# Start-up of the dense phase: first token load, first weight loads, and an early ScalarE square root

A Trainium2 kernel in raw Bass, reviewed for correctness before it was run.

## The reference

~~~python
import numpy as np
import jax
import jax.numpy as jnp
def _softmax(x, axis=-1):
    return jax.nn.softmax(x, axis=axis)
def _gelu(x):
    return jax.nn.gelu(x, approximate=True)
def _silu(x):
    return jax.nn.silu(x)
def _sigmoid(x):
    return jax.nn.sigmoid(x)
def _layernorm(x, axis=-1, eps=1e-05):
    m = jnp.mean(x, axis=axis, keepdims=True)
    v = jnp.var(x, axis=axis, keepdims=True)
    return (x - m) / jnp.sqrt(v + eps)
def _scatter_add(tgt, idx, src, axis=0):
    return tgt.at[idx].add(src)
def _segment_sum(src, seg, n):
    return jax.ops.segment_sum(src, seg, n)
kernel_name = 'mk_prb_d1_jaxref_r8_2254c7'
def setup_inputs(seed: int=0):
    np.random.seed(seed)
    _w = jnp.asarray
    def _L0_attn_setup():
        import jax, jax.numpy as jnp
        import numpy as np
        B, S, H = (1, 256, 512)
        NH = 32
        QK_NOPE, QK_ROPE, V_DIM = (128, 64, 128)
        Q_LORA, KV_LORA = (192, 64)
        EPS = 1e-06
        def _rms_norm(x, w):
            return x * jax.lax.rsqrt(jnp.mean(x * x, axis=-1, keepdims=True) + EPS) * w
        def _rope_cos_sin(seqlen, dim):
            freqs = 1.0 / 10000.0 ** (jnp.arange(0, dim, 2, dtype=jnp.float32) / dim)
            t = jnp.arange(seqlen, dtype=jnp.float32)
            ang = jnp.outer(t, freqs)
            return (jnp.cos(ang), jnp.sin(ang))
        def _apply_rope(x, cos, sin):
            x1 = x[..., 0::2]
            x2 = x[..., 1::2]
            r1 = x1 * cos - x2 * sin
            r2 = x1 * sin + x2 * cos
            return jnp.stack([r1, r2], axis=-1).reshape(x.shape)
        key = jax.random.key(seed)
        ks = jax.random.split(key, 7)
        s = 0.02
        return {'x': jax.random.normal(ks[0], (B, S, H), jnp.float32), 'wq_a': jax.random.normal(ks[1], (Q_LORA, H), jnp.float32) * s, 'q_norm_w': jnp.ones((Q_LORA,), jnp.float32), 'wq_b': jax.random.normal(ks[2], (NH * (QK_NOPE + QK_ROPE), Q_LORA), jnp.float32) * s, 'wkv_a': jax.random.normal(ks[3], (KV_LORA + QK_ROPE, H), jnp.float32) * s, 'kv_norm_w': jnp.ones((KV_LORA,), jnp.float32), 'wkv_b': jax.random.normal(ks[4], (NH * (QK_NOPE + V_DIM), KV_LORA), jnp.float32) * s, 'wo': jax.random.normal(ks[5], (H, NH * V_DIM), jnp.float32) * s}
    _L0_attn_in = _L0_attn_setup()
    def _L0_ffn_setup():
        import jax, jax.numpy as jnp
        import numpy as np
        M = 512
        K = 512
        def _make_2to4_mask(key, shape):
            scores = jax.random.normal(key, shape)
            g = scores.reshape(shape[0], shape[1] // 4, 4)
            rank = jnp.argsort(jnp.argsort(-jnp.abs(g), axis=-1), axis=-1)
            return (rank < 2).reshape(shape).astype(jnp.float32)
        key = jax.random.key(seed)
        k_x, k_w12, k_b12, k_w3, k_b3, k_m = jax.random.split(key, 6)
        x = jax.random.normal(k_x, (4, 256, K), dtype=jnp.float32)
        w12_dense = jax.random.normal(k_w12, (2 * M, K), dtype=jnp.float32) * (1.0 / np.sqrt(K))
        mask12 = _make_2to4_mask(k_m, (2 * M, K))
        w12 = w12_dense * mask12
        b12 = jax.random.normal(k_b12, (2 * M,), dtype=jnp.float32) * 0.01
        w3 = jax.random.normal(k_w3, (M, M), dtype=jnp.float32) * (1.0 / np.sqrt(M))
        b3 = jax.random.normal(k_b3, (M,), dtype=jnp.float32) * 0.01
        return {'x': x, 'w12': w12, 'b12': b12, 'w3': w3, 'b3': b3}
    _L0_ffn_in = _L0_ffn_setup()
    _d = {'L0_attn_x': _L0_attn_in['x'], 'L0_attn_wq_a': _L0_attn_in['wq_a'], 'L0_attn_q_norm_w': _L0_attn_in['q_norm_w'], 'L0_attn_wq_b': _L0_attn_in['wq_b'], 'L0_attn_wkv_a': _L0_attn_in['wkv_a'], 'L0_attn_kv_norm_w': _L0_attn_in['kv_norm_w'], 'L0_attn_wkv_b': _L0_attn_in['wkv_b'], 'L0_attn_wo': _L0_attn_in['wo'], 'L0_ffn_w12': _L0_ffn_in['w12'], 'L0_ffn_b12': _L0_ffn_in['b12'], 'L0_ffn_w3': _L0_ffn_in['w3'], 'L0_ffn_b3': _L0_ffn_in['b3']}
    _x0 = _d['L0_attn_x']
    _d['L0_attn_x'] = jax.random.normal(jax.random.fold_in(jax.random.key(seed), 1), (2, 1024, 512), dtype=_x0.dtype)
    del _x0
    return _d
def reference(L0_attn_x, L0_attn_wq_a, L0_attn_q_norm_w, L0_attn_wq_b, L0_attn_wkv_a, L0_attn_kv_norm_w, L0_attn_wkv_b, L0_attn_wo, L0_ffn_w12, L0_ffn_b12, L0_ffn_w3, L0_ffn_b3):
    def _L0_attn_ref(x, wq_a, q_norm_w, wq_b, wkv_a, kv_norm_w, wkv_b, wo):
        import jax, jax.numpy as jnp
        import numpy as np
        B, S, H = (1, 256, 512)
        NH = 32
        QK_NOPE, QK_ROPE, V_DIM = (128, 64, 128)
        Q_LORA, KV_LORA = (192, 64)
        EPS = 1e-06
        def _rms_norm(x, w):
            return x * jax.lax.rsqrt(jnp.mean(x * x, axis=-1, keepdims=True) + EPS) * w
        def _rope_cos_sin(seqlen, dim):
            freqs = 1.0 / 10000.0 ** (jnp.arange(0, dim, 2, dtype=jnp.float32) / dim)
            t = jnp.arange(seqlen, dtype=jnp.float32)
            ang = jnp.outer(t, freqs)
            return (jnp.cos(ang), jnp.sin(ang))
        def _apply_rope(x, cos, sin):
            x1 = x[..., 0::2]
            x2 = x[..., 1::2]
            r1 = x1 * cos - x2 * sin
            r2 = x1 * sin + x2 * cos
            return jnp.stack([r1, r2], axis=-1).reshape(x.shape)
        b, s, _ = x.shape
        cos, sin = _rope_cos_sin(s, QK_ROPE)
        q = _rms_norm(x @ wq_a.T, q_norm_w) @ wq_b.T
        q = q.reshape(b, s, NH, QK_NOPE + QK_ROPE)
        q_nope, q_pe = (q[..., :QK_NOPE], q[..., QK_NOPE:])
        q_pe = _apply_rope(q_pe, cos[None, :, None, :], sin[None, :, None, :])
        kv = x @ wkv_a.T
        kv_c, k_pe = (kv[..., :KV_LORA], kv[..., KV_LORA:])
        k_pe = _apply_rope(k_pe, cos[None, :, :], sin[None, :, :])
        kv_up = _rms_norm(kv_c, kv_norm_w) @ wkv_b.T
        kv_up = kv_up.reshape(b, s, NH, QK_NOPE + V_DIM)
        k_nope, v = (kv_up[..., :QK_NOPE], kv_up[..., QK_NOPE:])
        scale = 1.0 / jnp.sqrt(jnp.float32(QK_NOPE + QK_ROPE))
        scores = (jnp.einsum('bshd,bthd->bhst', q_nope, k_nope) + jnp.einsum('bshd,btd->bhst', q_pe, k_pe)) * scale
        causal = jnp.tril(jnp.ones((s, s), bool))
        scores = jnp.where(causal[None, None], scores, jnp.finfo(scores.dtype).min)
        probs = jax.nn.softmax(scores, axis=-1)
        out = jnp.einsum('bhst,bthd->bshd', probs, v).reshape(b, s, NH * V_DIM)
        return out @ wo.T
    def _L0_ffn_ref(x, w12, b12, w3, b3):
        import jax, jax.numpy as jnp
        import numpy as np
        M = 512
        K = 512
        def _make_2to4_mask(key, shape):
            scores = jax.random.normal(key, shape)
            g = scores.reshape(shape[0], shape[1] // 4, 4)
            rank = jnp.argsort(jnp.argsort(-jnp.abs(g), axis=-1), axis=-1)
            return (rank < 2).reshape(shape).astype(jnp.float32)
        x12 = jnp.einsum('bsk,mk->bsm', x, w12) + b12
        x1, x2 = jnp.split(x12, 2, axis=-1)
        x4 = jax.nn.silu(x1) * x2
        return jnp.einsum('bsm,nm->bsn', x4, w3) + b3
    x = L0_attn_x
    xn = _layernorm(x, axis=-1)
    x = x + _L0_attn_ref(xn, L0_attn_wq_a, L0_attn_q_norm_w, L0_attn_wq_b, L0_attn_wkv_a, L0_attn_kv_norm_w, L0_attn_wkv_b, L0_attn_wo) + _L0_ffn_ref(xn, L0_ffn_w12, L0_ffn_b12, L0_ffn_w3, L0_ffn_b3)
    return x
_drawn_inputs = setup_inputs
def setup_inputs(seed=0):
    import zlib
    import numpy as np
    out = dict(_drawn_inputs(seed))
    spreads = {'L0_attn_q_norm_w': (1.0, 0.6), 'L0_attn_kv_norm_w': (1.0, 0.6)}
    factors = {'L0_attn_wq_a': 8.0,
     'L0_attn_wq_b': 8.0,
     'L0_attn_wkv_a': 3.233,
     'L0_attn_wkv_b': 3.196,
     'L0_attn_wo': 3.264,
     'L0_ffn_b12': 8.0,
     'L0_ffn_b3': 6.118}
    for name, (base, spread) in spreads.items():
        noise = np.random.default_rng([zlib.crc32(name.encode()), seed]).standard_normal(out[name].shape)
        drawn = base * np.exp(spread * noise) if base else spread * noise
        out[name] = jnp.asarray(drawn.astype(out[name].dtype))
    for name, factor in factors.items():
        out[name] = (out[name] * factor).astype(out[name].dtype)
    return out
~~~

## The kernel before

This version passed the check below.

Parts that the change does not touch are left out, as marked.

~~~python
import numpy as np
from contextlib import ExitStack
import concourse.bass as bass
from concourse import mybir
from concourse.alu_op_type import AluOpType as ALU
ACT = mybir.ActivationFunctionType
AX = mybir.AxisListType
F32 = mybir.dt.float32
F32R = mybir.dt.float32r
F16 = mybir.dt.float16
BF16 = mybir.dt.bfloat16
P = 128
B, S, H = 2, 1024, 512
NH, NOPE, ROPE, VD = 32, 128, 64, 128
QL, KVL = 192, 64
FF = 512
TOK = B * S
NT = TOK // P
ST = S // P
KH = H // P
LAT = QL + KVL + ROPE
PAIRS = NH // 2
SCALE = 1.0 / float(np.sqrt(np.float32(NOPE + ROPE)))
LN_EPS, RMS_EPS = 1e-5, 1e-6
LAT_SPAN, ROPE_SPAN, LEN_EPS = 8.0, 256.0, 1e-30
O_SPAN, W_SPAN = 4096.0, 32768.0
ds = bass.ds
def dense(nc, io, scr, res):
    lat_hi, lat_lo, key_hi, key_lo, ch, cl, q_scale = (
        res[n] for n in ("lat_hi", "lat_lo", "key_hi", "key_lo", "ch", "cl", "q_scale"))
    TC = 4
    NCH = NT // TC
    MT = FF // P
    with ExitStack() as ctx:
        sb = lambda n, s, d: ctx.enter_context(nc.sbuf_tensor(n + "_sb", s, d))
        sem = lambda n: ctx.enter_context(nc.semaphore(n))
        banks = [ctx.enter_context(nc.psum_tensor(f"bank{i}", [P, 512], F32)) for i in range(8)]
        w12h, w12l = sb("w12h", [P, KH, 2 * FF], F32R), sb("w12l", [P, KH, 2 * FF], F32R)
        w3h, w3l = sb("w3h", [P, MT, H], F32R), sb("w3l", [P, MT, H], F32R)
        wlh, wll = sb("wlh", [P, KH, LAT], F32R), sb("wll", [P, KH, LAT], F32R)
        ident = sb("ident", [P, P], F32)
        b12 = sb("b12", [P, 2 * MT], F32)
        b3 = sb("b3", [P, H], F32)
        cos, sin = sb("cos_tok", [P, ST, ROPE // 2], F32), sb("sin_tok", [P, ST, ROPE // 2], F32)
        wcol = sb("wcol", [P, 4], F32)
        scl = sb("scl", [P, 4], F32)
        rope_sq, rope_len, rope_inv = sb("rope_sq", [P, 1], F32), sb("rope_len", [P, 1], F32), sb("rope_inv", [P, 1], F32)
        eps = sb("eps", [P, 3], F32)
        x, xn = sb("x", [P, TC, H], F32), sb("xn", [P, TC, H], F32)
        y = sb("y", [P, TC, H], F32)
        stage = y[:].rearrange("p t c -> p (t c)").rearrange("p (j c) -> p j c", j=2)
        st6, mv = sb("st6", [P, TC, 6], F32), sb("mv", [P, TC, 2], F32)
        fence = sb("fence", [P, 1], F32)
        sd, rsd = sb("sd", [P, TC], F32), sb("rsd", [P, TC], F32)
        xh, xl = sb("xh", [P, KH, TC * P], F32R), sb("xl", [P, KH, TC * P], F32R)
        lat = sb("lat", [P, TC, LAT], F32)
        junk = sb("junk", [P, TC, QL + KVL], BF16)
        ss, rms, rrms = sb("ss", [P, 2, TC], F32), sb("rms", [P, 2, TC], F32), sb("rrms", [P, 2, TC], F32)
        qn = sb("qn", [P, TC, 2 * P], F32)
        kn = sb("kn", [P, TC, KVL + ROPE + KVL], F32)
        rt = sb("rt", [P, 4, TC, ROPE // 2], F32)
        qkf = lat[:].rearrange("p t c -> p (t c)")[:, 0:8 * P].rearrange("p (j k c) -> p j k c", j=2, k=4)
        gate = sb("gate", [P, 2, 512], F32)
        hf = sb("hf", [P, 2, 512], F32)
        hh, hl = sb("hh", [P, MT, 512], F32R), sb("hl", [P, MT, 512], F32R)
        w_in, w_hi, w_lo = [sem("w_in0"), sem("w_in1")], sem("w_hi"), sem("w_lo")
        c_in, c_set, c_ready = sem("c_in"), sem("c_set"), sem("c_ready")
        x_in, y_init = sem("x_in"), sem("y_init")
        stats, mv_ready, sd_ready, rsd_ready, xn_ready = sem("stats"), sem("mv_ready"), sem("sd_ready"), sem("rsd_ready"), sem("xn_ready")
        xt_mm, xh_ready, xl_ready = sem("xt_mm"), sem("xh_ready"), sem("xl_ready")
        lat_mm, ss_ready, lat_ready, rms_ready, rrms_ready = sem("lat_mm"), sem("ss_ready"), sem("lat_ready"), sem("rms_ready"), sem("rrms_ready")
        qn_ready, cn_ready, c16_hi, rot_mul, rot_ready = sem("qn_ready"), sem("cn_ready"), sem("c16_hi"), sem("rot_mul"), sem("rot_ready")
        kt_mm, qkf_ready, qkh_ready, qkl_ready = sem("kt_mm"), sem("qkf_ready"), sem("qkh_ready"), sem("qkl_ready")
        up_mm, gate_ready, hf_ready, hh_ready, hl_ready = (
            sem(n) for n in ("up_mm", "gate_ready", "hf_ready", "hh_ready", "hl_ready"))
        down_mm, y_ready, y_out = sem("down_mm"), sem("y_ready"), sem("y_out")
        rope_in, sq_ready, len_ready, inv_ready, scl_ready = (
            sem(n) for n in ("rope_in", "sq_ready", "len_ready", "inv_ready", "scl_ready"))
        pieces = [("w12", k, 1, w12h, w12l) for k in range(KH)]
        pieces = [("w_lat", 0, 2, wlh, wll), ("w_lat", 2, 2, wlh, wll)] + pieces
        pieces += [("w3", 0, 2, w3h, w3l), ("w3", 2, 2, w3h, w3l)]
        NP = len(pieces)
        NORM_AT = 1
        TURN_AT = {1: (0, 1), 2: (2, 3)}
        SPLIT_AT = {1: (0, 1)}
        SPLIT_LAST = (2, 3)
        NP_LAT, NP_UP = 2, 2 + KH
        def staged(i):
            name, k, n, hi, lo = pieces[i]
            w = io[name].shape[2]
            return stage[:, i % 2, 0:n * w].rearrange("p (k c) -> p k c", k=n), hi[:, k:k + n, :], lo[:, k:k + n, :]
        block = ctx.enter_context(nc.Block())
        @block.sync
        def _(sp):
            sp.dma_start(x[:], io["x"][:, 0:TC, :]).then_inc(x_in, 16)
            sp.dma_start(ident[:], io["ident"]).then_inc(y_out, 16)
            sp.wait_ge(c_set, 1)
            for dst, src in ((b12[:], io["b12"]), (b3[:], io["b3"].broadcast_to([P, H])),
                             (cos[:], io["cos_tok"]), (sin[:], io["sin_tok"]), (wcol[0:KVL, 0:1], io["kvw"]),
                             (wcol[ROPE:P, 1:2], io["kvw"]), (wcol[:, 2:3], io["qnw0"]), (wcol[:, 3:4], io["qnw1"])):
                sp.dma_start(dst, src).then_inc(c_in, 16)
            for i in range(NP):
                if i >= 2:
                    sp.wait_ge(w_lo, i - 1)
                name, k, n, _, _ = pieces[i]
                sp.dma_start(staged(i)[0], io[name][:, k:k + n, :]).then_inc(w_in[i % 2], 16)
            sp.dma_start(gate[:], io["w_rope"]).then_inc(rope_in, 16)
            for n in range(NCH - 1):
                sp.wait_ge(xn_ready, TC * (n + 1))
                sp.wait_ge(y_init, n + 1)
                sp.dma_start(x[:], io["x"][:, ds(TC * n + TC, TC), :]).then_inc(x_in, 16)
                for t in range(TC):
                    sp.wait_ge(y_ready, TC * n + t + 1)
                    sp.dma_start(scr["y"][:, ds(TC * n + t, 1), :], y[:, t:t + 1, :]).then_inc(y_out, 16)
            for t in range(TC):
                sp.wait_ge(y_ready, TC * (NCH - 1) + t + 1)
                sp.dma_start(scr["y"][:, TC * (NCH - 1) + t, :], y[:, t, :]).then_inc(y_out, 16)
            sp.wait_ge(y_out, 16 * (NT + 1))
        @block.gpsimd
        def _(pool):
            pool.wait_ge(c_in, 16 * 8)
            half = ROPE // 2
            for n in range(NCH):
                pool.wait_ge(lat_ready, TC * (n + 1))
                c = cos[:, ds(TC * (n % 2), TC), :]
                s = sin[:, ds(TC * (n % 2), TC), :]
                ev, od = lat[:, :, LAT - ROPE:LAT - half], lat[:, :, LAT - half:LAT]
                nc.gpsimd.tensor_tensor(rt[:, 0], ev, c, ALU.mult)
                nc.gpsimd.tensor_tensor(rt[:, 1], od, s, ALU.mult)
                nc.gpsimd.tensor_tensor(rt[:, 2], ev, s, ALU.mult)
                nc.gpsimd.tensor_tensor(rt[:, 3], od, c, ALU.mult).then_inc(rot_mul, 1)
                pool.wait_ge(rot_mul, n + 1)
                nc.gpsimd.tensor_tensor(kn[:, :, KVL:KVL + half], rt[:, 0], rt[:, 1], ALU.subtract)
                nc.gpsimd.tensor_tensor(kn[:, :, KVL + half:KVL + ROPE], rt[:, 2], rt[:, 3],
                                        ALU.add).then_inc(rot_ready, 1)
                pool.wait_ge(w_lo, NP)
                pool.wait_ge(y_out, 16 * (TC * n + 1))
                for t in range(TC):
                    op = nc.gpsimd.tensor_tensor(y[:, t, :], x[:, t, :], b3[:], ALU.add)
                op.then_inc(y_init, 1)
        @block.scalar
        def _(act):
            def split_weights(i):
                act.wait_ge(w_in[i % 2], 16 * (i // 2 + 1))
                src, hi, _ = staged(i)
                nc.scalar.activation(hi, src, ACT.Copy).then_inc(w_hi, 1)
            def norm_root(n):
                act.wait_ge(mv_ready, TC * (n + 1))
                nc.scalar.activation(sd[:], mv[:, :, 1], ACT.Sqrt, bias=eps[:, 0:1]).then_inc(sd_ready, 1)
            def input_hi(n):
                for t in range(TC):
                    act.wait_ge(xt_mm, TC * n + t + 1)
                    nc.scalar.activation(xh[:, :, t * P:(t + 1) * P],
                                         banks[t % 2][:].rearrange("p (k c) -> p k c", k=KH), ACT.Copy).then_inc(xh_ready, 1)
            def latents(n):
                for t in range(TC):
                    act.wait_ge(lat_mm, TC * n + t + 1)
                    bank = banks[2 + t % 2]
                    nc.scalar.activation(junk[:, t, 0:QL], bank[:, 0:QL], ACT.Square, accum_out=ss[:, 0, t:t + 1])
                    nc.scalar.activation(junk[:, t, QL:QL + KVL], bank[:, QL:QL + KVL], ACT.Square,
                                         accum_out=ss[:, 1, t:t + 1]).then_inc(ss_ready, 1)
                    nc.scalar.activation(lat[:, t, :], bank[:, 0:LAT], ACT.Copy).then_inc(lat_ready, 1)
                act.wait_ge(ss_ready, TC * (n + 1))
                nc.scalar.activation(rms[:, 0, :], ss[:, 0, :], ACT.Sqrt, bias=eps[:, 1:2], scale=1.0 / QL)
                nc.scalar.activation(rms[:, 1, :], ss[:, 1, :], ACT.Sqrt, bias=eps[:, 1:2],
                                     scale=1.0 / KVL).then_inc(rms_ready, 1)
            def up_gate(n, m):
                act.wait_ge(up_mm, MT * n + m + 1)
                nc.scalar.activation(gate[:, m % 2, :], banks[4 + 2 * (m % 2)][:], ACT.Silu,
                                     bias=b12[:, m:m + 1]).then_inc(gate_ready, 1)
            def hidden_hi(n, m):
                act.wait_ge(hf_ready, MT * n + m + 1)
                nc.scalar.activation(hh[:, m, :], hf[:, m % 2, :], ACT.Copy).then_inc(hh_ready, 1)
            def latents_hi(n, tiles):
                for t in tiles:
                    act.wait_ge(kt_mm, TC * n + t + 1)
                    if t >= 2:
                        act.wait_ge(qkl_ready, TC * n + t - 1)
                    bank = banks[2 + t % 2]
                    for kind in range(4):
                        op = nc.scalar.activation(qkf[:, t % 2, kind, :], bank[:, kind * P:(kind + 1) * P],
                                                  ACT.Copy, scale=scl[:, kind:kind + 1])
                    op.then_inc(qkf_ready, 1)
                    act.wait_ge(qkf_ready, TC * n + t + 1)
                    at = ds(TC * P * n + t * P, P)
                    nc.scalar.activation(key_hi[:, :, at], qkf[:, t % 2, 0:2], ACT.Copy)
                    nc.scalar.activation(lat_hi[:, :, at], qkf[:, t % 2, 2:4], ACT.Copy).then_inc(qkh_ready, 1)
            def chunk(n, more):
                for m in range(MT):
                    up_gate(n, m)
                    if m >= 1:
                        hidden_hi(n, m - 1)
                    latents_hi(n, SPLIT_AT.get(m, ()))
                    if m == NORM_AT and more:
                        norm_root(n + 1)
                hidden_hi(n, MT - 1)
                if more:
                    input_hi(n + 1)
                latents_hi(n, SPLIT_LAST)
                if more:
                    act.wait_ge(qkl_ready, TC * (n + 1))
                    latents(n + 1)
            act.wait_ge(c_ready, 2)
            norm_root(0)
            for i in range(NP_LAT):
                split_weights(i)
            input_hi(0)
            for i in range(NP_LAT, NP_UP):
                split_weights(i)
            latents(0)
            for i in range(NP_UP, NP):
                split_weights(i)
            act.wait_ge(rope_in, 16)
            nc.scalar.activation(hf[:], gate[:], ACT.Square, accum_out=rope_sq[:]).then_inc(sq_ready, 1)
            act.wait_ge(sq_ready, 1)
            nc.scalar.activation(rope_len[:], rope_sq[:], ACT.Sqrt, bias=eps[:, 2:3], scale=float(H)).then_inc(len_ready, 1)
            act.wait_ge(scl_ready, 1)
            for n in range(NCH - 1):
                chunk(n, True)
            chunk(NCH - 1, False)
        @block.vector
        def _(dve):
            nc.vector.memset(wcol[:], 1.0).then_inc(c_set, 1)
            nc.vector.memset(eps[:, 0:1], LN_EPS)
            nc.vector.memset(eps[:, 1:2], RMS_EPS)
            nc.vector.memset(eps[:, 2:3], LEN_EPS)
            nc.vector.memset(scl[:, 0:2], LAT_SPAN)
            nc.vector.memset(ch[:, :, KVL:], 1.0)
            dve.wait_ge(c_in, 16 * 8)
            nc.vector.tensor_scalar(q_scale[:, 0:2], wcol[:, 0:2], -SCALE / LAT_SPAN, None, ALU.mult).then_inc(c_ready, 1)
            nc.vector.tensor_copy(scl[:, 2:4], wcol[:, 2:4]).then_inc(c_ready, 1)
            def split_weights(i):
                dve.wait_ge(w_hi, i + 1)
                src, hi, lo = staged(i)
                nc.vector.tensor_tensor(lo, src, hi.bitcast(F32), ALU.subtract).then_inc(w_lo, 1)
            def rope_scales():
                dve.wait_ge(len_ready, 1)
                nc.vector.reciprocal(rope_inv[:], rope_len[:]).then_inc(inv_ready, 1)
                nc.vector.tensor_scalar(q_scale[:, 2:3], rope_len[:], -SCALE / ROPE_SPAN, None, ALU.mult)
                for h, rows in ((0, slice(KVL, P)), (1, slice(0, ROPE))):
                    nc.vector.tensor_scalar(q_scale[rows, h:h + 1], rope_len[rows], -SCALE / ROPE_SPAN, None, ALU.mult)
                dve.wait_ge(inv_ready, 1)
                for h, rows in ((0, slice(KVL, P)), (1, slice(0, ROPE))):
                    op = nc.vector.tensor_scalar(scl[rows, h:h + 1], rope_inv[rows], ROPE_SPAN, None, ALU.mult)
                op.then_inc(scl_ready, 1)
            def layer_norm(n):
                dve.wait_ge(x_in, 16 * (n + 1))
                for t in range(TC):
                    nc.vector.bn_stats(st6[:, t, :], x[:, t, :]).then_inc(stats, 1)
                dve.wait_ge(stats, TC * (n + 1))
                nc.vector.memset(fence[:], 0.0)
                for t in range(TC):
                    nc.vector.bn_aggr(mv[:, t, :], st6[:, t, :]).then_inc(mv_ready, 1)
                dve.wait_ge(sd_ready, n + 1)
                nc.vector.reciprocal(rsd[:], sd[:]).then_inc(rsd_ready, 1)
                dve.wait_ge(rsd_ready, n + 1)
                for t in range(TC):
                    nc.vector.tensor_scalar(xn[:, t, :], x[:, t, :], mv[:, t, 0:1], rsd[:, t:t + 1],
                                            ALU.subtract, ALU.mult).then_inc(xn_ready, 1)
            def input_lo(n):
                for t in range(TC):
                    dve.wait_ge(xh_ready, TC * n + t + 1)
                    cols = slice(t * P, (t + 1) * P)
                    nc.vector.tensor_tensor(xl[:, :, cols], banks[t % 2][:].rearrange("p (k c) -> p k c", k=KH),
                                            xh[:, :, cols].bitcast(F32), ALU.subtract).then_inc(xl_ready, 1)
            def latents(n):
                dve.wait_ge(rms_ready, n + 1)
                nc.vector.reciprocal(rrms[:], rms[:]).then_inc(rrms_ready, 1)
                dve.wait_ge(rrms_ready, n + 1)
                for t in range(TC):
                    nc.vector.tensor_scalar(qn[:, t, 0:QL], lat[:, t, 0:QL], rrms[:, 0, t:t + 1], None, ALU.mult)
                    nc.vector.tensor_scalar(qn[:, t, QL:2 * P], lat[:, t, P:QL], rrms[:, 0, t:t + 1], None,
                                            ALU.mult).then_inc(qn_ready, 1)
                    for to in (0, KVL + ROPE):
                        op = nc.vector.tensor_scalar(kn[:, t, to:to + KVL], lat[:, t, QL:QL + KVL],
                                                     rrms[:, 1, t:t + 1], None, ALU.mult)
                    op.then_inc(cn_ready, 1)
                dve.wait_ge(cn_ready, TC * (n + 1))
                nc.vector.tensor_copy(ch[:, ds(TC * n, TC), 0:KVL], kn[:, :, 0:KVL]).then_inc(c16_hi, 1)
                dve.wait_ge(c16_hi, n + 1)
                nc.vector.tensor_tensor(cl[:, ds(TC * n, TC), :], kn[:, :, 0:KVL], ch[:, ds(TC * n, TC), 0:KVL],
                                        ALU.subtract)
            def hidden(n, m):
                if m >= 2:
                    dve.wait_ge(hl_ready, MT * n + m - 1)
                dve.wait_ge(gate_ready, MT * n + m + 1)
                nc.vector.scalar_tensor_tensor(out=hf[:, m % 2, :], in0=banks[5 + 2 * (m % 2)][:],
                                               scalar=b12[:, MT + m:MT + m + 1], in1=gate[:, m % 2, :],
                                               op0=ALU.add, op1=ALU.mult).then_inc(hf_ready, 1)
            def hidden_lo(n, m):
                dve.wait_ge(hh_ready, MT * n + m + 1)
                nc.vector.tensor_tensor(hl[:, m, :], hf[:, m % 2, :], hh[:, m, :].bitcast(F32),
                                        ALU.subtract).then_inc(hl_ready, 1)
            def latents_lo(n, tiles):
                for t in tiles:
                    dve.wait_ge(qkh_ready, TC * n + t + 1)
                    at = ds(TC * P * n + t * P, P)
                    nc.vector.tensor_tensor(key_lo[:, :, at], qkf[:, t % 2, 0:2], key_hi[:, :, at], ALU.subtract)
                    nc.vector.tensor_tensor(lat_lo[:, :, at], qkf[:, t % 2, 2:3], lat_hi[:, 0:1, at].bitcast(F32),
                                            ALU.subtract)
                    nc.vector.tensor_tensor(lat_hi[64:P, 1, at], qkf[64:P, t % 2, 3], lat_hi[64:P, 1, at].bitcast(F32),
                                            ALU.subtract).then_inc(qkl_ready, 1)
            def chunk(n, more):
                latents(n)
                for m in range(MT):
                    hidden(n, m)
                    if m >= 1:
                        hidden_lo(n, m - 1)
                    latents_lo(n, SPLIT_AT.get(m, ()))
                    if m == NORM_AT and more:
                        layer_norm(n + 1)
                hidden_lo(n, MT - 1)
                if more:
                    input_lo(n + 1)
                latents_lo(n, SPLIT_LAST)
                dve.wait_ge(y_init, n + 1)
                for t in range(TC):
                    dve.wait_ge(down_mm, TC * n + t + 1)
                    nc.vector.tensor_tensor(y[:, t, :], banks[4 + t][:], y[:, t, :], ALU.add).then_inc(y_ready, 1)
            layer_norm(0)
            for i in range(NP_LAT):
                split_weights(i)
            input_lo(0)
            for i in range(NP_LAT, NP):
                split_weights(i)
            rope_scales()
            for n in range(NCH - 1):
                chunk(n, True)
            chunk(NCH - 1, False)
        @block.tensor
        def _(pe):
            def three(out, terms):
                n = len(terms)
                for i, (lh, ll, rh, rl) in enumerate(terms):
                    nc.tensor.matmul(out, lh, rh, start=(i == 0), stop=False)
                    nc.tensor.matmul(out, lh, rl, start=False, stop=False)
                    mm = nc.tensor.matmul(out, ll, rh, start=False, stop=(i == n - 1))
                return mm
            def turn_input(n):
                for t in range(TC):
                    pe.wait_ge(xn_ready, TC * n + t + 1)
                    if t >= 2:
                        pe.wait_ge(xl_ready, TC * n + t - 1)
                    for k in range(KH):
                        mm = nc.tensor.transpose(banks[t % 2][:, k * P:(k + 1) * P], xn[:, t, k * P:(k + 1) * P], ident[:])
                    mm.then_inc(xt_mm, 1)
            def latents(n, sums_before):
                for t in range(TC):
                    pe.wait_ge(xl_ready, TC * n + t + 1)
                    if t >= 2:
                        pe.wait_ge(lat_ready, TC * n + t - 1)
                    if t == TC - 1 and sums_before is not None:
                        pe.wait_ge(y_ready, sums_before)
                    cols = slice(t * P, (t + 1) * P)
                    three(banks[2 + t % 2][:, 0:LAT],
                          [(xh[:, k, cols], xl[:, k, cols], wlh[:, k, :], wll[:, k, :]) for k in range(KH)]).then_inc(lat_mm, 1)
            def turn_latents(n, tiles):
                for t in tiles:
                    if t == 0:
                        pe.wait_ge(qn_ready, TC * (n + 1))
                        pe.wait_ge(cn_ready, TC * (n + 1))
                        pe.wait_ge(rot_ready, n + 1)
                    if t >= 2:
                        pe.wait_ge(qkf_ready, TC * n + t - 1)
                    bank = banks[2 + t % 2]
                    nc.tensor.transpose(bank[:, 0:P], kn[:, t, 0:KVL + ROPE], ident[:])
                    nc.tensor.transpose(bank[:, P:2 * P], kn[:, t, KVL:], ident[:])
                    nc.tensor.transpose(bank[:, 2 * P:3 * P], qn[:, t, 0:P], ident[:])
                    nc.tensor.transpose(bank[:, 3 * P:4 * P], qn[:, t, P:2 * P], ident[:]).then_inc(kt_mm, 1)
            def chunk(n, more):
                pe.wait_ge(w_lo, NP_UP)
                for m in range(MT):
                    if m >= 2:
                        pe.wait_ge(hf_ready, MT * n + m - 1)
                    for half in range(2):
                        w = slice(half * FF + m * P, half * FF + (m + 1) * P)
                        mm = three(banks[4 + 2 * (m % 2) + half][:],
                                   [(w12h[:, k, w], w12l[:, k, w], xh[:, k, :], xl[:, k, :]) for k in range(KH)])
                    mm.then_inc(up_mm, 1)
                    turn_latents(n, TURN_AT.get(m, ()))
                if more:
                    turn_input(n + 1)
                pe.wait_ge(hl_ready, MT * (n + 1))
                pe.wait_ge(w_lo, NP)
                for t in range(TC):
                    cols = slice(t * P, (t + 1) * P)
                    three(banks[4 + t][:], [(hh[:, m, cols], hl[:, m, cols], w3h[:, m, :], w3l[:, m, :])
                                            for m in range(MT)]).then_inc(down_mm, 1)
                if more:
                    pe.wait_ge(qkf_ready, TC * (n + 1))
                    latents(n + 1, TC * (n + 1))
            pe.wait_ge(y_out, 16)
            turn_input(0)
            pe.wait_ge(w_lo, NP_LAT)
            latents(0, None)
            for n in range(NCH - 1):
                chunk(n, True)
            chunk(NCH - 1, False)
def attention(nc, io, scr, res):
    lat_hi, lat_lo, key_hi, key_lo, ch, cl, q_scale, wo_out = (
        res[n] for n in ("lat_hi", "lat_lo", "key_hi", "key_lo", "ch", "cl", "q_scale", "wo_out"))
    BLK = 4
    HALF = S // 512
    WINS = B * PAIRS
    WIN = ST
    STEPS = WINS * WIN
    LAG = 5
    NHL, NPT, NPS = 4, 4, 5
    SLOT = KVL + 2
    SHORT, LONG = 0, 1
    with ExitStack() as ctx:
        sb = lambda n, s, d: ctx.enter_context(nc.sbuf_tensor(n + "_sb", s, d))
        sem = lambda n: ctx.enter_context(nc.semaphore(n))
        score_long = ctx.enter_context(nc.psum_tensor("score_long", [P, 4, 512], F32))
        score_short = ctx.enter_context(nc.psum_tensor("score_short", [P, 512], F32))
        flip = ctx.enter_context(nc.psum_tensor("flip", [P, 512], F32))
        acc = ctx.enter_context(nc.psum_tensor("acc", [P, 512], F32))
        proj = ctx.enter_context(nc.psum_tensor("proj", [P, 512], F32))
        absorbed, of_out = proj[:, 0:2 * P], proj[:, 2 * P:]
        ident, mask = sb("ident2", [P, P], F32), sb("mask", [P, P], F32)
        ident_b, mask_b = sb("ident_b", [P, P], BF16), sb("mask_b", [P, P], BF16)
        cosT, sinT = sb("cosT", [P, 2, S], F32), sb("sinT", [P, S], F32)
        raw = [sb(f"wqk{j}", [P, 2, 2 * P + KVL], F32) for j in range(2)]
        wf = [sb(f"wq_f{j}", [P, 2, 2 * P], F32) for j in range(2)]
        wh = [sb(f"wq_h{j}", [P, 2, 2 * P], F32R) for j in range(2)]
        wl = [sb(f"wq_l{j}", [P, 2, 2 * P], F32R) for j in range(2)]
        qh, ql = sb("qh", [P, 4, S], F16), sb("ql", [P, 4, S], F16)
        rot = sb("rot", [P, 2, 512], F32)
        qf = sb("qf", [P, 2, 2, 512], F32)
        prob = [sb("prob_short", [P, 2, 512], F32), sb("prob_long", [P, 2, S], F32)]
        prob_hl = sb("prob_hl", [P, NHL, 2 * S], F16)
        prob_t = sb("prob_t", [P, NPT, 2 * ST, P], F16)
        pth, ptl = sb("pth_short", [P, NPS, 512], F16), sb("ptl_short", [P, NPS, 512], F16)
        shift, rtot = sb("shift", [P, 2 * WIN, 2], F32), sb("rtot", [P, 2, 2], F32)
        o = sb("o", [P, 2, ST, P], F32)
        wv, wo, kvw2 = sb("wv", [P, 2, KVL], F32), sb("wo", [P, 2, H], F32), sb("kvw2", [P, 1], F32)
        NCONST, const_in, cast_ready = 3, sem("const_in"), sem("cast_ready")
        w_in, wo_in = [sem("wq_in0"), sem("wq_in1")], sem("wo_in")
        absorb_mm, lat_ready, wh_ready, wl_ready = (sem(n) for n in ("absorb_mm", "wlat_ready", "wh_ready", "wl_ready"))
        vo_mm, wo_ready = sem("vo_mm"), sem("wo_ready")
        proj_mm, proj_out, rot_mul, rot_add, qh_ready, ql_ready = (
            sem(n) for n in ("proj_mm", "proj_out", "rot_mul", "rot_add", "qh_ready", "ql_ready"))
        first_in, rot_in = [sem("first_in0"), sem("first_in1")], [sem("rot_in0"), sem("rot_in1")]
        first_mul, first_add, first_low, tables_ready = sem("first_mul"), sem("first_add"), sem("first_low"), sem("tables_ready")
        score_mm, shift_ready, exp_ready = ([sem(n + "_short"), sem(n + "_long")] for n in ("score", "shift", "exp"))
# ... lines 446 to 458 left out
        PIECE = {0: (1, 3), 2: (2, 0), 4: (2, 1), 6: (2, 2)}
        PIECE_FIRST = {0: (1, 2), 1: (1, 3), 4: (2, 0), 5: (2, 1), 7: (2, 2)}
        HIGH = {1: (0, 1), 5: (2, 3)}
        HIGH_FIRST = {3: (0, 1), 6: (2, 3)}
# ... lines 463 to 475 left out
        def _(sp):
            def load_w(p):
                j = p % 2
                sp.dma_start(raw[j][:].rearrange("p h c -> p (h c)"), io["wqk"][:, p, :]).then_inc(w_in[j], 16)
                sp.dma_start(wf[j][:, :, KVL:KVL + 2 * ROPE], io["wqp"][:, p, :, :]).then_inc(w_in[j], 16)
            def load_wo(pair):
                heads = slice(2 * pair, 2 * pair + 2)
                sp.dma_start(wv[:], io["wv"][:, heads, :]).then_inc(wo_in, 16)
                sp.dma_start(wo[:], io["wo"][:, heads, :]).then_inc(wo_in, 16)
            def swap_halves(k):
                c = k % 2
# ... lines 487 to 502 left out
            for j, (dst, src) in enumerate(((ident, "ident"), (mask, "mask"))):
                sp.dma_start(dst[:], io[src]).then_inc(o_out[j], 16)
            for dst, src in ((sinT, "sinT"), (cosT, "cosT"), (kvw2, "kvw2")):
                sp.dma_start(dst[:], io[src]).then_inc(const_in, 16)
            load_wo(0)
            for k in range(2):
# ... lines 509 to 527 left out
        def _(pe):
            def absorb(p):
                j = p % 2
                pe.wait_ge(w_in[j], 32 * (p // 2 + 1))
                for t in range(2):
                    for h in range(2):
# ... lines 534 to 641 left out
        def _(act):
            def exp(s, kind):
# ... lines 644 to 646 left out
                nc.scalar.activation(prob[kind][:, s % 2, 0:width(s, kind)], score_of(s, kind), ACT.Exp,
                                     bias=shift[:, s % (2 * WIN), kind:kind + 1], scale=-1.0).then_inc(exp_ready[kind], 1)
            def high_long(s):
                if s >= NHL:
# ... lines 651 to 815 left out
def combine(nc, io, scr, wo_out):
    NR = NT // 2
    G = 2
    PG = PAIRS // G
    with ExitStack() as ctx:
        sb = lambda n, s, d: ctx.enter_context(nc.sbuf_tensor(n + "_sb", s, d))
        sem = lambda n: ctx.enter_context(nc.semaphore(n))
        acc = [ctx.enter_context(nc.psum_tensor(f"sum{i}", [P, 512], F32)) for i in range(2)]
        norm = ctx.enter_context(nc.psum_tensor("norm", [P, 512], F32))
        woh, wol = sb("woh", [P, PAIRS, H], F16), sb("wol", [P, PAIRS, H], F16)
        ones, eps = sb("ones", [P, P], F32), sb("eps3", [P, 1], F32)
        junk = sb("junk3", [P, PAIRS, H], BF16)
        sq, size, scale, inverse = sb("sq", [P, 1], F32), sb("size", [P, 1], F32), sb("scale", [P, 1], F32), sb("inverse", [P, 1], F32)
# ... lines 829 to 861 left out
        def _(pool):
# ... lines 863 to 867 left out
            for t in range(NT):
                pool.wait_ge(y_ready, t + 1)
                pool.dma_start(io["out"][:, t, :], y[:, t % 2, :]).then_inc(stored, 16)
                pool.wait_ge(stored, 16 * (t + 1))
                if t + 2 < NT:
# ... lines 873 to 894 left out
        def _(act):
# ... lines 896 to 905 left out
            act.wait_ge(norm_mm, 1)
            nc.scalar.activation(size[:], norm[:, 0:1], ACT.Sqrt, bias=eps[:], scale=1.0 / (W_SPAN * W_SPAN)).then_inc(size_ready, 1)
            act.wait_ge(scale_ready, 1)
            for p in range(PAIRS):
# ... lines 910 to 913 left out
        def _(dve):
            def low(t):
                for g in range(G):
                    dve.wait_ge(oh_ready, G * t + g + 1)
                    half = o_hl[:, t % 2, g, :]
                    nc.vector.scalar_tensor_tensor(out=half[:, PG * P:], in0=o[:, t % 2, g, :], scalar=O_SPAN,
                                                   in1=half[:, 0:PG * P], op0=ALU.mult, op1=ALU.subtract).then_inc(ol_ready, 1)
            nc.vector.memset(eps[:], LEN_EPS).then_inc(set_ready, 1)
            low(0)
            dve.wait_ge(size_ready, 1)
# ... lines 924 to 937 left out
def build(nc, io):
    scr = {n: nc.dram_tensor(n, s, F32, kind="Internal").ap() for n, s in (
        ("y", (P, NT, H)), ("o", (PAIRS, B, P, ST * P)))}
    with ExitStack() as ctx:
        with ExitStack() as inner:
            res = {n: inner.enter_context(nc.sbuf_tensor(n, s, d)) for n, s, d in (
                ("lat_hi", [P, 2, TOK], F32R), ("lat_lo", [P, 1, TOK], F32R), ("key_hi", [P, 2, TOK], F16),
                ("key_lo", [P, 2, TOK], F16), ("ch", [P, NT, KVL + 2], F16), ("cl", [P, NT, KVL], F16), ("q_scale", [P, 3], F32))}
            dense(nc, io, scr, res)
            res["wo_out"] = ctx.enter_context(nc.sbuf_tensor("wo_out", [P, PAIRS, H], F32, side="right"))
            attention(nc, io, scr, res)
        combine(nc, io, scr, res["wo_out"])
def _tables():
    half = ROPE // 2
# ... lines 952 to 999 left out
def kernel(**inputs):
# ... lines 1001 to 1004 left out
    io = {k: nc.dram_tensor(k, v.shape, mybir.dt.from_np(v.dtype), kind="ExternalInput").ap()
          for k, v in arrays.items()}
    io["out"] = nc.dram_tensor("out", (P, NT, H), F32, kind="ExternalOutput").ap()
    build(nc, io)
    r = _run(nc, [arrays], core_ids=[0])
    return r.results[0]["out"].transpose(1, 0, 2).reshape(B, S, H)
~~~

## The change

The change shortens the head of the dense phase. The first chunk of `x` arrives as four per-tile DMAs, each with its own semaphore. The first two weight pieces are queued ahead of the small constants instead of behind the `c_set` wait. ScalarE runs a one-column `Sqrt` early, so the activation table is in place when the first layer-norm root needs it.

~~~diff
--- before.py
+++ after.py
@@ -65,8 +65,9 @@
         hh, hl = sb("hh", [P, MT, 512], F32R), sb("hl", [P, MT, 512], F32R)
         w_in, w_hi, w_lo = [sem("w_in0"), sem("w_in1")], sem("w_hi"), sem("w_lo")
         c_in, c_set, c_ready = sem("c_in"), sem("c_set"), sem("c_ready")
         x_in, y_init = sem("x_in"), sem("y_init")
+        x_first = [sem(f"x_first{t}") for t in range(TC)]
         stats, mv_ready, sd_ready, rsd_ready, xn_ready = sem("stats"), sem("mv_ready"), sem("sd_ready"), sem("rsd_ready"), sem("xn_ready")
         xt_mm, xh_ready, xl_ready = sem("xt_mm"), sem("xh_ready"), sem("xl_ready")
         lat_mm, ss_ready, lat_ready, rms_ready, rrms_ready = sem("lat_mm"), sem("ss_ready"), sem("lat_ready"), sem("rms_ready"), sem("rrms_ready")
         qn_ready, cn_ready, c16_hi, rot_mul, rot_ready = sem("qn_ready"), sem("cn_ready"), sem("c16_hi"), sem("rot_mul"), sem("rot_ready")
@@ -91,20 +92,24 @@
             return stage[:, i % 2, 0:n * w].rearrange("p (k c) -> p k c", k=n), hi[:, k:k + n, :], lo[:, k:k + n, :]
         block = ctx.enter_context(nc.Block())
         @block.sync
         def _(sp):
-            sp.dma_start(x[:], io["x"][:, 0:TC, :]).then_inc(x_in, 16)
+            def load_weights(i):
+                name, k, n, _, _ = pieces[i]
+                sp.dma_start(staged(i)[0], io[name][:, k:k + n, :]).then_inc(w_in[i % 2], 16)
+            for t in range(TC):
+                sp.dma_start(x[:, t, :], io["x"][:, t, :]).then_inc(x_first[t], 16)
             sp.dma_start(ident[:], io["ident"]).then_inc(y_out, 16)
+            for i in range(2):
+                load_weights(i)
             sp.wait_ge(c_set, 1)
             for dst, src in ((b12[:], io["b12"]), (b3[:], io["b3"].broadcast_to([P, H])),
                              (cos[:], io["cos_tok"]), (sin[:], io["sin_tok"]), (wcol[0:KVL, 0:1], io["kvw"]),
                              (wcol[ROPE:P, 1:2], io["kvw"]), (wcol[:, 2:3], io["qnw0"]), (wcol[:, 3:4], io["qnw1"])):
                 sp.dma_start(dst, src).then_inc(c_in, 16)
-            for i in range(NP):
-                if i >= 2:
-                    sp.wait_ge(w_lo, i - 1)
-                name, k, n, _, _ = pieces[i]
-                sp.dma_start(staged(i)[0], io[name][:, k:k + n, :]).then_inc(w_in[i % 2], 16)
+            for i in range(2, NP):
+                sp.wait_ge(w_lo, i - 1)
+                load_weights(i)
             sp.dma_start(gate[:], io["w_rope"]).then_inc(rope_in, 16)
             for n in range(NCH - 1):
                 sp.wait_ge(xn_ready, TC * (n + 1))
                 sp.wait_ge(y_init, n + 1)
@@ -200,8 +205,10 @@
                 if more:
                     act.wait_ge(qkl_ready, TC * (n + 1))
                     latents(n + 1)
             act.wait_ge(c_ready, 2)
+            act.wait_ge(c_set, 1)
+            nc.scalar.activation(sd[:, 0:1], eps[:, 0:1], ACT.Sqrt, bias=eps[:, 0:1])
             norm_root(0)
             for i in range(NP_LAT):
                 split_weights(i)
             input_hi(0)
@@ -243,10 +250,13 @@
                 for h, rows in ((0, slice(KVL, P)), (1, slice(0, ROPE))):
                     op = nc.vector.tensor_scalar(scl[rows, h:h + 1], rope_inv[rows], ROPE_SPAN, None, ALU.mult)
                 op.then_inc(scl_ready, 1)
             def layer_norm(n):
-                dve.wait_ge(x_in, 16 * (n + 1))
-                for t in range(TC):
+                if n >= 1:
+                    dve.wait_ge(x_in, 16 * n)
+                for t in range(TC):
+                    if n == 0:
+                        dve.wait_ge(x_first[t], 16)
                     nc.vector.bn_stats(st6[:, t, :], x[:, t, :]).then_inc(stats, 1)
                 dve.wait_ge(stats, TC * (n + 1))
                 nc.vector.memset(fence[:], 0.0)
                 for t in range(TC):
~~~

## The check

The check is the build for the chip, then a run in the instruction-level simulator with its race detector on. The run must end, and the outputs must be finite and agree with the reference within bounds. The ways it can end:

A. it passes
B. a data race: two accesses to the same memory (SBUF, PSUM or DRAM) that nothing orders, a PSUM bank conflict among them
C. a semaphore race: a wait that different increments can meet, or an increment or clear that is not ordered with a wait and can change what the wait sees
D. deadlock or hang: instructions wait on each other for ever, whether the build finds the cycle, the simulator stops, or the run times out
E. NaN or inf turns up in an output or on the way
F. wrong values: finite, but they differ from the reference by more than the check allows
G. a read of memory that was never written or still holds another tile's data, or an access out of bounds
H. the build refuses the kernel: no space, an operand or instruction that the hardware rules do not allow, or a check of the builder such as low-precision accumulation
I. the chip stops the program with an error

## The review, before the run

**First chunk of `x`.**
- Each `x_first[t]` receives exactly one DMA (16), and `dve.wait_ge(x_first[t], 16)` precedes the `bn_stats` of that tile. A partial count from another DMA cannot meet the wait.
- All four waits precede `mv_ready`, `xn_ready` and everything downstream.
- GpSimd reads `x` for `y_init` behind `lat_ready`. That descends from `xn_ready`, so it is still ordered after all four loads.
- The reload of `x` waits on `xn_ready >= 4` and `y_init >= 1`, so it cannot overtake a reader.

**`x_in` counts.** The first chunk no longer increments it. Chunk n's load is the n-th increment, and `layer_norm(n)` waits for `16 * n`: 16, 32, 48 for n = 1, 2, 3. Three loads are issued in `range(NCH - 1)`. No other wait on `x_in` appears in this phase.

**Weight pieces.**
- Pieces 0 and 1 go to the two halves of `stage` (the `y` buffer), which nobody has touched yet. They never depended on `c_set`.
- Piece 2 waits `w_lo >= 1`, which follows piece 0's split, so `w_in[0]` never has two DMAs in flight. Piece 3 waits `w_lo >= 2`.
- The thresholds `16 * (i // 2 + 1)` still match.

**Constants.** The `wcol` DMAs stay behind `c_set`. `ident` still gives the first 16 of `y_out`, so later `y_out` counts are unchanged. No cycle appears: SP waits for `c_set`, which DVE raises in its first instruction.

**Early `Sqrt`, inputs.** It reads `eps[:, 0:1]`. `c_set` is raised by the `wcol` memset, which precedes the `eps` memset, so that wait does not cover `eps`. `act.wait_ge(c_ready, 2)` does, because both `c_ready` increments come from DVE instructions after the `eps` memsets. The kernel already relies on a later completion covering earlier instructions: the first `Square` into `ss` carries no increment, and the second one's `ss_ready` covers it. The operands are `[P, 1]` fp32, and sqrt(2e-5) is finite.

**Early `Sqrt`, output: the least trusted place.**
- It writes `sd[:, 0:1]` and has no `then_inc`. `norm_root(0)` then writes all four columns of `sd`, so column 0 is written twice by ScalarE.
- The only wait between them is `act.wait_ge(mv_ready, TC)`. `mv_ready` comes from DVE's `bn_aggr`, whose predecessors are `x_first`, `stats` and `c_in`. None of these descends from the warm-up.
- So no semaphore says that the first write has completed when the second starts; only ScalarE's queue order stands between them.
- This kernel does not lean on queue order elsewhere for a reused buffer. `hidden` waits `hl_ready >= MT * n + m - 1`, DVE's own increment, before overwriting the `hf` slot DVE read two steps back. ACT's reader is already covered by `hh_ready`, so this wait serves only a same-engine hazard.
- Later `norm_root` calls are ordered through `sd_ready`, then DVE, then `mv_ready`. The warm-up has no such chain.
- If the detector demands a completion edge inside one engine, this pair is a write-after-write race. If it accepts in-order writes on one engine, it is harmless.

The values would be right either way: `norm_root(0)` overwrites column 0, and `sd_ready` is raised only after that full write, before DVE's `reciprocal`. A private scratch column, or an increment and wait on the warm-up, would close the matter.

**Other points.** Four more semaphores bring this phase to about 48. Slices `x[:, t, :]` and `io["x"][:, t, :]` both have shape `[128, 512]`. No PSUM bank use changes, and numerics are unchanged.

Chances: A 39%, B 54%, C 2%, D 1%, E 1%, F 1%, G 1%, H 1%, I 0%.

Forecast: B.

## The result

The version failed with a data race.

~~~text
RaceCondition: Single-core race (core 0)
WRITE(sd_sb) without proper synchronization with prior op WRITE(sd_sb) which is Activation instruction #1, but this WRITE is only synchronized with Activation instructions through #0.
Prior Instruction I-186 : ACT Activation wait:S[c_set]>=1 out=[dt.float32@sd_sb_set:[[4, 128], [1, 1]]] in=[dt.float32@eps_sb_set:[[3, 128], [1, 1]], dt.float32@eps_sb_set:[[3, 128], [1, 1]], 1, 0] func=ActivationFunctionType.Sqrt 
Current Instruction I-188 : ACT Activation wait:S[mv_ready]>=4 out=[dt.float32@sd_sb_set:[[4, 128], [1, 4]]] in=[dt.float32@mv_sb_set+1:[[8, 128], [2, 4]], dt.float32@eps_sb_set:[[3, 128], [1, 1]], 1, 0] func=ActivationFunctionType.Sqrt  update:S[sd_ready]++1
~~~

## The repair

A later version passed the same check. Against the failing version:

~~~diff
--- before.py
+++ after.py
@@ -60,18 +60,19 @@
         kn = sb("kn", [P, TC, KVL + ROPE + KVL], F32)
         rt = sb("rt", [P, 4, TC, ROPE // 2], F32)
         qkf = lat[:].rearrange("p t c -> p (t c)")[:, 0:8 * P].rearrange("p (j k c) -> p j k c", j=2, k=4)
         gate = sb("gate", [P, 2, 512], F32)
         hf = sb("hf", [P, 2, 512], F32)
         hh, hl = sb("hh", [P, MT, 512], F32R), sb("hl", [P, MT, 512], F32R)
         w_in, w_hi, w_lo = [sem("w_in0"), sem("w_in1")], sem("w_hi"), sem("w_lo")
         c_in, c_set, c_ready = sem("c_in"), sem("c_set"), sem("c_ready")
         x_in, y_init = sem("x_in"), sem("y_init")
+        warm = sb("warm", [P, 1], F32)
         x_first = [sem(f"x_first{t}") for t in range(TC)]
         stats, mv_ready, sd_ready, rsd_ready, xn_ready = sem("stats"), sem("mv_ready"), sem("sd_ready"), sem("rsd_ready"), sem("xn_ready")
         xt_mm, xh_ready, xl_ready = sem("xt_mm"), sem("xh_ready"), sem("xl_ready")
         lat_mm, ss_ready, lat_ready, rms_ready, rrms_ready = sem("lat_mm"), sem("ss_ready"), sem("lat_ready"), sem("rms_ready"), sem("rrms_ready")
         qn_ready, cn_ready, c16_hi, rot_mul, rot_ready = sem("qn_ready"), sem("cn_ready"), sem("c16_hi"), sem("rot_mul"), sem("rot_ready")
         kt_mm, qkf_ready, qkh_ready, qkl_ready = sem("kt_mm"), sem("qkf_ready"), sem("qkh_ready"), sem("qkl_ready")
         up_mm, gate_ready, hf_ready, hh_ready, hl_ready = (
             sem(n) for n in ("up_mm", "gate_ready", "hf_ready", "hh_ready", "hl_ready"))
         down_mm, y_ready, y_out = sem("down_mm"), sem("y_ready"), sem("y_out")
@@ -199,49 +200,46 @@
                     if m == NORM_AT and more:
                         norm_root(n + 1)
                 hidden_hi(n, MT - 1)
                 if more:
                     input_hi(n + 1)
                 latents_hi(n, SPLIT_LAST)
                 if more:
                     act.wait_ge(qkl_ready, TC * (n + 1))
                     latents(n + 1)
-            act.wait_ge(c_ready, 2)
             act.wait_ge(c_set, 1)
-            nc.scalar.activation(sd[:, 0:1], eps[:, 0:1], ACT.Sqrt, bias=eps[:, 0:1])
+            nc.scalar.activation(warm[:], eps[:, 0:1], ACT.Sqrt, bias=eps[:, 0:1])
             norm_root(0)
             for i in range(NP_LAT):
                 split_weights(i)
             input_hi(0)
+            act.wait_ge(c_ready, 2)
             for i in range(NP_LAT, NP_UP):
                 split_weights(i)
             latents(0)
             for i in range(NP_UP, NP):
                 split_weights(i)
             act.wait_ge(rope_in, 16)
             nc.scalar.activation(hf[:], gate[:], ACT.Square, accum_out=rope_sq[:]).then_inc(sq_ready, 1)
             act.wait_ge(sq_ready, 1)
             nc.scalar.activation(rope_len[:], rope_sq[:], ACT.Sqrt, bias=eps[:, 2:3], scale=float(H)).then_inc(len_ready, 1)
             act.wait_ge(scl_ready, 1)
             for n in range(NCH - 1):
                 chunk(n, True)
             chunk(NCH - 1, False)
         @block.vector
         def _(dve):
-            nc.vector.memset(wcol[:], 1.0).then_inc(c_set, 1)
+            nc.vector.memset(wcol[:], 1.0)
             nc.vector.memset(eps[:, 0:1], LN_EPS)
             nc.vector.memset(eps[:, 1:2], RMS_EPS)
-            nc.vector.memset(eps[:, 2:3], LEN_EPS)
+            nc.vector.memset(eps[:, 2:3], LEN_EPS).then_inc(c_set, 1)
             nc.vector.memset(scl[:, 0:2], LAT_SPAN)
             nc.vector.memset(ch[:, :, KVL:], 1.0)
-            dve.wait_ge(c_in, 16 * 8)
-            nc.vector.tensor_scalar(q_scale[:, 0:2], wcol[:, 0:2], -SCALE / LAT_SPAN, None, ALU.mult).then_inc(c_ready, 1)
-            nc.vector.tensor_copy(scl[:, 2:4], wcol[:, 2:4]).then_inc(c_ready, 1)
             def split_weights(i):
                 dve.wait_ge(w_hi, i + 1)
                 src, hi, lo = staged(i)
                 nc.vector.tensor_tensor(lo, src, hi.bitcast(F32), ALU.subtract).then_inc(w_lo, 1)
             def rope_scales():
                 dve.wait_ge(len_ready, 1)
                 nc.vector.reciprocal(rope_inv[:], rope_len[:]).then_inc(inv_ready, 1)
                 nc.vector.tensor_scalar(q_scale[:, 2:3], rope_len[:], -SCALE / ROPE_SPAN, None, ALU.mult)
                 for h, rows in ((0, slice(KVL, P)), (1, slice(0, ROPE))):
@@ -322,18 +320,21 @@
                 hidden_lo(n, MT - 1)
                 if more:
                     input_lo(n + 1)
                 latents_lo(n, SPLIT_LAST)
                 dve.wait_ge(y_init, n + 1)
                 for t in range(TC):
                     dve.wait_ge(down_mm, TC * n + t + 1)
                     nc.vector.tensor_tensor(y[:, t, :], banks[4 + t][:], y[:, t, :], ALU.add).then_inc(y_ready, 1)
             layer_norm(0)
+            dve.wait_ge(c_in, 16 * 8)
+            nc.vector.tensor_scalar(q_scale[:, 0:2], wcol[:, 0:2], -SCALE / LAT_SPAN, None, ALU.mult).then_inc(c_ready, 1)
+            nc.vector.tensor_copy(scl[:, 2:4], wcol[:, 2:4]).then_inc(c_ready, 1)
             for i in range(NP_LAT):
                 split_weights(i)
             input_lo(0)
             for i in range(NP_LAT, NP):
                 split_weights(i)
             rope_scales()
             for n in range(NCH - 1):
                 chunk(n, True)
             chunk(NCH - 1, False)
~~~

## Which parts matter

Each of these was run through the same check:

- the repair without its part at lines 215 to 215 (from `for i in range(NP_LAT, NP_UP):`) of the failing version: passed the check
- only the part of the repair at lines 230 to 238 (from `nc.vector.memset(wcol[:], 1.0).then_inc(c_set, 1)`) of the failing version: deadlocked ("DeadlockException: Deadlock detected! / simulate(): machine quiescent with 39 timeline(s) still parked — deadlock: /   core 0 I-127: parked on SemWait { wait: SyncWait { sync_type: semaphore, id: 123, ant_name: Some("lat_ready"), wait_mode: sem_ge_imm, wait_value: Some(4), wait_reg: None }, receive_overhead_ns: 35 }")
- the repair without its part at lines 208 to 210 (from `act.wait_ge(c_ready, 2)`) of the failing version: deadlocked ("DeadlockException: Deadlock detected! / simulate(): machine quiescent with 39 timeline(s) still parked — deadlock: /   core 0 I-127: parked on SemWait { wait: SyncWait { sync_type: semaphore, id: 123, ant_name: Some("lat_ready"), wait_mode: sem_ge_imm, wait_value: Some(4), wait_reg: None }, receive_overhead_ns: 35 }")
- the repair without its part at lines 230 to 238 (from `nc.vector.memset(wcol[:], 1.0).then_inc(c_set, 1)`) of the failing version: failed with a data race ("RaceCondition: Single-core race (core 0) / READ(eps_sb) without proper synchronization with prior op WRITE(eps_sb) which is DVE instruction #2, but this READ is only synchronized with DVE instructions through #1. / Prior Instruction I-530 : DVE Memset out=[dt.float32@eps_sb_set:[[3, 128], [1, 1]]] mode=Const constant=925353388 ")
- the repair without its part at lines 331 to 331 (from `for i in range(NP_LAT):`) of the failing version: deadlocked ("DeadlockException: Deadlock detected! / simulate(): machine quiescent with 47 timeline(s) still parked — deadlock: /   core 0 I-127: parked on SemWait { wait: SyncWait { sync_type: semaphore, id: 123, ant_name: Some("lat_ready"), wait_mode: sem_ge_imm, wait_value: Some(4), wait_reg: None }, receive_overhead_ns: 35 }")
- only the part of the repair at lines 69 to 69 (from `x_first = [sem(f"x_first{t}") for t in range(TC)]`) of the failing version: failed with a data race, as before

## Why

**The fault.** The change adds this line on ScalarE:

`nc.scalar.activation(sd[:, 0:1], eps[:, 0:1], ACT.Sqrt, bias=eps[:, 0:1])`

It has no `then_inc`. The next ScalarE compute instruction is in `norm_root(0)`, which writes all four columns of `sd[:]`, column 0 included. Its only wait is `act.wait_ge(mv_ready, TC * (n + 1))`. With n = 0 that is `mv_ready >= 4`, the wait printed on I-188, so the later write is `norm_root(0)` and not a later call.

**How the message comes about.** `mv_ready` is raised by DVE's `bn_aggr`. Behind it lie `x_first`, `stats`, `c_in` and earlier DVE work, and none of these descends from the warm-up. When I-188 starts, its waits prove no Activation instruction complete, hence "only synchronized with Activation instructions through #0". The warm-up is "Activation instruction #1", and both write `sd` column 0. Here the detector did not take ScalarE's queue order alone as proof that the first write had completed.

Later `norm_root` calls are not exposed. `sd_ready` carries the previous write to DVE, whose later `mv_ready` increments bring it back to ScalarE. The version before had no earlier writer of `sd`.

**What removes it.** The repair declares `warm` and sends the warm-up's output there. `warm` is written once and never read, and `sd` again has `norm_root(0)` as its first writer. This is a real cure: the overlapping write is gone. Declaring `warm` alone left the race as before, so the redirected output is what counts.

**What the rest does.** The other lines take `c_ready` out of ScalarE's path before `norm_root(0)` and, except for the later `c_ready` wait, belong together.
- In the failing version `act.wait_ge(c_ready, 2)` covered the warm-up's read of `eps`, and the tool did not object to that read. The repair drops that early wait, so `c_set` must cover `eps`, and its increment moves from the `wcol` memset to the last `eps` memset. Without the DVE part, the run raced on `eps`: the read was synchronised through DVE #1 (the `wcol` memset), but the write was DVE #2.
- The two `c_ready` increments move behind `layer_norm(0)`. With the DVE part alone nobody raises `c_ready`, and ScalarE waits at its top for ever. Without the re-insertion after `layer_norm(0)`, nobody raises it either, and ScalarE stops at the new wait after `input_hi(0)`.
- Without the ScalarE part, the old wait stays. ScalarE's order is then `c_ready` wait, warm-up, `norm_root(0)`. DVE's order is `layer_norm(0)`, which waits for `sd_ready`, then the `c_ready` increments. ScalarE waits for an increment that DVE issues only after `sd_ready`, and `sd_ready` comes from `norm_root(0)` behind ScalarE's wait. That is a cycle.
- The later `act.wait_ge(c_ready, 2)` can go: the repair passed without it. ScalarE's first use of `scl` is behind `act.wait_ge(scl_ready, 1)`, a later DVE increment.

**Not settled.** The smallest repair the evidence points to is `warm` with the output redirected to it, and both early waits kept. That combination was not run. An increment on the warm-up with a wait before `norm_root(0)` would also give the missing edge; not run.

## On a chip

Probably harmless. The Trainium skill's page "PSUM — Partial Sum Buffer" calls ScalarE's queue strict FIFO, which suggests the later write lands last, but nothing shown measures two overlapping ScalarE writes with no wait on the first one between them. Were the order to fail, column 0 of `sd` could hold the warm-up's value when `reciprocal` reads it, and tile 0 of the first chunk would then be normalised wrongly; the review's "The values would be right either way" took that order for granted.

## The review in hindsight

The forecast was right, and the cause named is the one the tool reports. The deciding step was "So no semaphore says that the first write has completed when the second starts; only ScalarE's queue order stands between them." It came from tracing what `mv_ready` descends from, and the message says the same. The reading of `eps` also held: the review said `c_set` does not cover it and `c_ready` does, and the run without the DVE part of the repair raced on `eps` once the `c_ready` wait was gone. The suggested private scratch column is the shape of the repair.

One real weakness is that the detector's rule was left open ("If the detector demands a completion edge inside one engine"), which kept 39% on passing. The precedent quoted, the `hl_ready` wait in `hidden`, is a write-after-read on DVE. Closer ones were on ScalarE itself: `act.wait_ge(ss_ready, TC * (n + 1))`, `act.wait_ge(sq_ready, 1)` and the `qkf_ready` wait in `latents_hi` each make ScalarE wait on its own increment before touching what it just wrote. They are read-after-write, but they show that this kernel does not treat ScalarE's program order as completion.

## What to carry to other kernels

When a warm-up or dummy instruction is added, look at its output as closely as its inputs: a borrowed buffer makes it a writer that the next real write must be ordered after. Under this race detector, the two overlapping ScalarE writes to SBUF needed a semaphore path from the first one's completion or an explicit drain between them, and a wait on another engine's work gives that path only if that work descends from the first write or from a later compute instruction or drain of the same engine. A scratch tile that nothing else writes or reads removes this overlap, but the warm-up's reads still need their own ordering. When a wait is then moved or dropped, list everything it covered, since `c_ready` here was also ordering the read of `eps`.
